# A change to a kernel

A Trainium2 kernel in Tile. Each change is traced through the code before it is run; then its result is given, and at the end why.

## The inputs

The reference program's inputs, by name, type and shape:

~~~text
L0_attn_x: float32 [4, 512, 256]
L0_attn_Wqk: float32 [256, 256]
L0_attn_bqk: float32 [256]
L0_attn_Wv: float32 [256, 256]
L0_attn_bv: float32 [256]
L0_attn_Wu: float32 [256, 256]
L0_attn_bu: float32 [256]
L0_attn_Wo: float32 [256, 256]
L0_attn_bo: float32 [256]
L0_attn_ln_g: float32 [256]
L0_attn_ln_b: float32 [256]
L0_ffn_gate_kernel: float32 [256, 8]
L0_ffn_w0_kernel: float32 [8, 256, 512]
L0_ffn_w1_kernel: float32 [8, 256, 512]
L0_ffn_wo_kernel: float32 [8, 512, 256]
~~~

## The kernel

This version passes the check below.

~~~python
import math
from contextlib import ExitStack
import concourse.bass as bass
import concourse.tile as tile
from concourse import mybir
from concourse._compat import with_exitstack
from concourse.masks import make_identity
F32 = mybir.dt.float32
I32 = mybir.dt.int32
U32 = mybir.dt.uint32
AF = mybir.ActivationFunctionType
ALU = mybir.AluOpType
AX = mybir.AxisListType
PSUM = bass.MemoryType.PSUM
ENGINES = (
    mybir.EngineType.PE, mybir.EngineType.Activation, mybir.EngineType.DVE,
    mybir.EngineType.Pool, mybir.EngineType.SP,
)
P = 128
LN_EPS = 1e-5
GUESS = 0.375**0.2
GUESS_BITS = 0x5F3759DF + round(math.log2(GUESS) * 2**23)
HEAD_DIM = 16
@with_exitstack
def kernel_body(
    ctx: ExitStack,
    tc: tile.TileContext,
    x: bass.AP,
    wqk: bass.AP,
    wv: bass.AP,
    wu: bass.AP,
    wo: bass.AP,
    cols: bass.AP,
    bv: bass.AP,
    bo: bass.AP,
    gate: bass.AP,
    w0: bass.AP,
    w1: bass.AP,
    w2: bass.AP,
    out: bass.AP,
):
    nc = tc.nc
    B, N, E = x.shape
    NE, _, M = w0.shape
    NT = N // P
    EC = E // P
    MC = M // P
    HPC = P // HEAD_DIM
    T = B * N
    TOPK = 2
    FULL = T * TOPK // P
    USUAL = FULL - NE // 2
    EARLY = 2 * N * TOPK // P - NE + 1
    SURE = T * TOPK // P - NE + 1
    REG = T + P
    ROW = E + 4
    OW = MC * E
    const = ctx.enter_context(tc.tile_pool(name="const", bufs=1))
    xpool = ctx.enter_context(tc.tile_pool(name="x", bufs=B))
    carry = ctx.enter_context(tc.tile_pool(name="carry", bufs=2))
    work = ctx.enter_context(tc.tile_pool(name="work", bufs=2))
    small = ctx.enter_context(tc.tile_pool(name="small", bufs=2))
    blk = ctx.enter_context(tc.tile_pool(name="blk", bufs=4))
    dram = ctx.enter_context(tc.tile_pool(name="dram", bufs=1, space=bass.MemoryType.DRAM))
    psum = ctx.enter_context(tc.tile_pool(name="psum", bufs=8, space=PSUM))
    SLOT = NT * E
    AT = {"kT": 0, "tok": 3, "feat": 9, "uT": 12, "kv": 15}
    COUNT = {"kT": 3, "tok": 6, "feat": 3, "uT": 3, "kv": 3}
    arena = const.tile([P, 16, SLOT], F32, name="arena")
    turns = dict.fromkeys(AT, 0)
    def att(tag):
        i = turns[tag] % COUNT[tag]
        turns[tag] += 1
        if tag == "kv":
            return arena[:, AT[tag], bass.ts(i, E)]
        return arena[:, AT[tag] + i, :]
    xg = dram.tile([NE * REG + P, ROW], F32, name="xg")
    y = dram.tile([T + P, E], F32, name="y")
    def load(name, src):
        t = const.tile(list(src.shape), F32, tag=name, name=name)
        nc.sync.dma_start(out=t, in_=src)
        return t
    def load_x(b):
        t = xpool.tile([P, NT, E], F32, tag="x", name=f"x_{b}")
        nc.sync.dma_start(out=t, in_=x[b].rearrange("(t p) e -> p t e", p=P))
        return t
    xs = [load_x(0)]
    wqk_sb = load("wqk", wqk.rearrange("(c p) h -> p c h", p=P))
    cols_sb = load("cols", cols)
    wv_sb = load("wv", wv.rearrange("(c p) h -> p c h", p=P))
    xs.append(load_x(1))
    bv_sb = load("bv", bv.partition_broadcast(P))
    wu_sb = load("wu", wu.rearrange("(c p) h -> p c h", p=P))
    xs.append(load_x(2))
    bo_sb = load("bo", bo.partition_broadcast(P))
    wo_sb = load("wo", wo.rearrange("(c p) h -> p c h", p=P))
    gate_sb = load("gate", gate.rearrange("(c p) e -> p c e", p=P))
    for b in range(3, B):
        xs.append(load_x(b))
    hw_sb = [const.tile([P, NE * OW], F32, name=f"w{i}_sb") for i in range(2)]
    for e in range(NE):
        for i, src in enumerate((w0, w1)):
            nc.sync.dma_start(
                out=hw_sb[i][:, bass.ts(e, OW)].rearrange("p (c m) -> p c m", c=EC),
                in_=src[e].rearrange("(c p) m -> p c m", p=P),
            )
    w2_sb = arena[:, 0:NE, :].rearrange("p e w -> p (e w)")
    staging = [arena[:, 12 + i, :] for i in range(4)]
    def load_w2():
        for e in range(NE):
            nc.sync.dma_start(
                out=arena[:, e, :].rearrange("p (c d) -> p c d", c=MC),
                in_=w2[e].rearrange("(c p) d -> p c d", p=P),
            )
    ident = const.tile([P, P], F32)
    make_identity(nc, ident)
    head_mask = const.tile([P, HPC, HEAD_DIM], F32)
    nc.gpsimd.memset(head_mask, 1.0)
    nc.gpsimd.affine_select(
        out=head_mask, in_=head_mask, compare_op=ALU.is_ge, fill=0.0, base=0,
        pattern=[[-HEAD_DIM, HPC], [0, HEAD_DIM]], channel_multiplier=1,
    )
    nc.gpsimd.affine_select(
        out=head_mask, in_=head_mask, compare_op=ALU.is_ge, fill=0.0, base=HEAD_DIM - 1,
        pattern=[[HEAD_DIM, HPC], [0, HEAD_DIM]], channel_multiplier=-1,
    )
    head_mask = head_mask.rearrange("p h d -> p (h d)")
    upto = const.tile([P, NE, NE], F32)
    nc.gpsimd.memset(upto, 1.0)
    nc.gpsimd.affine_select(
        out=upto, in_=upto, compare_op=ALU.is_ge, fill=0.0, base=0,
        pattern=[[1, NE], [-1, NE]], channel_multiplier=0,
    )
    earlier = const.tile([P, P], F32)
    nc.gpsimd.memset(earlier, 1.0)
    nc.gpsimd.affine_select(
        out=earlier, in_=earlier, compare_op=ALU.is_ge, fill=0.0, base=-1,
        pattern=[[1, P]], channel_multiplier=-1,
    )
    ones = const.tile([P, P], F32)
    nc.gpsimd.memset(ones, 1.0)
    def counting(name, shape, pattern, base=0, per_partition=0, dtype=F32):
        t = const.tile(shape, dtype, name=name)
        nc.gpsimd.iota(
            t, pattern=pattern, base=base, channel_multiplier=per_partition,
            allow_small_or_imprecise_dtypes=True,
        )
        return t
    token_i = counting("token", [P, B * NT], [[P, B * NT]], per_partition=1, dtype=I32)
    spare_i = counting("spare", [P, 1], [[0, 1]], base=T, per_partition=1, dtype=I32)
    experts = counting("experts", [P, NE], [[1, NE]])
    spread = counting("spread", [P, NE], [[REG // P, NE]])
    region = counting("region", [P, NE], [[REG, NE]])
    ends = counting("ends", [1, NE, T // P], [[0, NE], [P, T // P]], base=P)
    ordinal = counting("ordinal", [1, FULL, NE], [[1, FULL], [0, NE]])
    rows = counting("rows", [1, FULL], [[P, FULL]])
    step = const.tile([1, NE], F32, name="step")
    nc.gpsimd.memset(step, float(NE * REG))
    done = const.tile([1, NE], F32, name="done")
    empty = const.tile([P, ROW], F32, name="empty")
    nc.gpsimd.memset(empty, 0.0)
    nc.gpsimd.tensor_copy(empty[:, E + 1 : E + 2].bitcast(I32), spare_i)
    def apart(ins, b):
        for group in ("writes", "reads"):
            tc.declare_no_dep(ins.ins, group=group, reason="other rows of xg")
        tc.add_to_no_dep_group("writes", ins.ins)
        for known in range(b):
            tc.add_to_no_dep_group(f"after {known}", ins.ins)
    apart(nc.sync.dma_start(out=xg[NE * REG : NE * REG + P, :], in_=empty), 0)
    def layernorm(dst, src, b, which):
        mv = small.tile([P, NT, 2], F32, tag="mv", name=f"mv_{which}_{b}")
        for t in range(NT):
            st = small.tile([P, 6], F32, tag="st", name=f"st_{which}_{b}_{t}")
            nc.vector.bn_stats(out=st, in_=src[:, t, :])
            nc.vector.bn_aggr(out=mv[:, t, :], in_=st)
        var = small.tile([P, NT], F32, tag="var", name=f"var_{which}_{b}")
        nc.vector.tensor_scalar(var, mv[:, :, 1], LN_EPS, None, ALU.add)
        rs = small.tile([P, NT], F32, tag="rs", name=f"rs_{which}_{b}")
        nt = small.tile([P, NT], F32, tag="nt", name=f"nt_{which}_{b}")
        nc.vector.tensor_scalar(nt.bitcast(I32), var.bitcast(I32), 1, None, ALU.arith_shift_right)
        nc.vector.tensor_scalar(
            rs.bitcast(I32), nt.bitcast(I32), -1.0, float(GUESS_BITS), ALU.mult, ALU.add
        )
        nc.vector.tensor_tensor(nt, rs, rs, ALU.mult)
        nc.vector.tensor_tensor(nt, nt, var, ALU.mult)
        nc.vector.scalar_tensor_tensor(nt, nt, -1.25 / GUESS**3, nt, ALU.add, ALU.mult)
        nc.vector.scalar_tensor_tensor(rs, nt, 1.875 / GUESS, rs, ALU.add, ALU.mult)
        nc.vector.tensor_tensor(nt, rs, rs, ALU.mult)
        nc.vector.scalar_tensor_tensor(nt, nt, -0.5, var, ALU.mult, ALU.mult)
        nc.vector.scalar_tensor_tensor(rs, nt, 1.5, rs, ALU.add, ALU.mult)
        nc.vector.scalar_tensor_tensor(nt, mv[:, :, 0], -1.0, rs, ALU.mult, ALU.mult)
        for t in range(NT):
            if t % 2:
                nc.scalar.activation(
                    dst[:, t, :], src[:, t, :], AF.Identity, bias=nt[:, t : t + 1], scale=rs[:, t : t + 1]
                )
            else:
                nc.vector.tensor_scalar(
                    dst[:, t, :], src[:, t, :], rs[:, t : t + 1], nt[:, t : t + 1], ALU.mult, ALU.add
                )
    def transposed(src, c, name):
        ps = psum.tile([P, N], F32, tag="a", name=name)
        for t in range(NT):
            nc.tensor.transpose(ps[:, bass.ts(t, P)], src[:, t, bass.ts(c, P)], ident)
        return ps
    def attention(b):
        xb = xs[b]
        xn = att("tok").rearrange("p (t e) -> p t e", t=NT)
        layernorm(xn, xb, b, "1")
        for t in range(NT):
            nc.gpsimd.tensor_tensor(xb[:, t, :], xb[:, t, :], bo_sb, ALU.add)
        yield
        xT = att("feat").rearrange("p (c n) -> p c n", c=EC)
        for c in range(EC):
            nc.scalar.copy(xT[:, c, :], transposed(xn, c, f"xTp_{b}_{c}"))
        yield
        kT = att("kT").rearrange("p (c n) -> p c n", c=EC)
        for c in range(EC):
            ps = psum.tile([P, N], F32, tag="a", name=f"qp_{b}_{c}")
            for k in range(EC):
                nc.tensor.matmul(
                    ps, lhsT=wqk_sb[:, k, bass.ts(c, P)], rhs=xT[:, k, :],
                    start=(k == 0), stop=(k == EC - 1),
                )
            ex = work.tile([P, N], F32, tag="ex", name=f"ex_{b}_{c}", bufs=4)
            nc.scalar.activation(ex, ps, AF.Exp, bias=cols_sb[:, 0, c : c + 1])
            nc.vector.tensor_scalar(ex, ex, 1.0, -1.0, ALU.min, ALU.add)
            nc.vector.scalar_tensor_tensor(
                kT[:, c, :], ps, cols_sb[:, 0, c : c + 1], ex, ALU.add, ALU.max
            )
        yield
        v = att("tok").rearrange("p (t e) -> p t e", t=NT)
        for t0 in range(0, NT, 2):
            ps = psum.tile([P, 2, E], F32, tag="a", name=f"vp_{b}_{t0}")
            for t in range(t0, t0 + 2):
                for k in range(EC):
                    nc.tensor.matmul(
                        ps[:, t - t0, :], lhsT=xT[:, k, bass.ts(t, P)], rhs=wv_sb[:, k, :],
                        start=(k == 0), stop=(k == EC - 1),
                    )
            vz = work.tile([P, 2, E], F32, tag="ex", name=f"vz_{b}_{t0}", bufs=4)
            nc.vector.tensor_tensor(
                vz, ps, bv_sb.unsqueeze(1).to_broadcast([P, 2, E]), ALU.add
            )
            nc.scalar.activation(v[:, t0 : t0 + 2, :], vz, AF.Silu)
        uT = att("uT").rearrange("p (c n) -> p c n", c=EC)
        for c in range(EC):
            ps = psum.tile([P, N], F32, tag="a", name=f"up_{b}_{c}")
            for k in range(EC):
                nc.tensor.matmul(
                    ps, lhsT=wu_sb[:, k, bass.ts(c, P)], rhs=xT[:, k, :],
                    start=(k == 0), stop=(k == EC - 1),
                )
            nc.scalar.activation(uT[:, c, :], ps, AF.Silu, bias=cols_sb[:, 1, c : c + 1])
        yield
        kn = att("tok").rearrange("p (t e) -> p t e", t=NT)
        for t0 in range(0, NT, 2):
            ps = psum.tile([P, 2, E], F32, tag="a", name=f"knp_{b}_{t0}")
            for t in range(t0, t0 + 2):
                for c in range(EC):
                    nc.tensor.transpose(
                        ps[:, t - t0, bass.ts(c, P)], kT[:, c, bass.ts(t, P)], ident
                    )
            nc.vector.tensor_copy(kn[:, t0 : t0 + 2, :], ps)
        yield
        kv = att("kv").rearrange("p (c n) -> p c n", c=EC)
        ps = psum.tile([P, EC, P], F32, tag="a", name=f"kvp_{b}")
        for c in range(EC):
            for t in range(NT):
                nc.tensor.matmul(
                    ps[:, c, :], lhsT=kn[:, t, bass.ts(c, P)], rhs=v[:, t, bass.ts(c, P)],
                    start=(t == 0), stop=(t == NT - 1),
                )
        nc.vector.tensor_tensor(
            kv, ps, head_mask.unsqueeze(1).to_broadcast([P, EC, P]), ALU.mult
        )
        yield
        o = att("tok").rearrange("p (t e) -> p t e", t=NT)
        for t0 in range(0, NT, 2):
            ps = psum.tile([P, 2, E], F32, tag="a", name=f"op_{b}_{t0}")
            for t in range(t0, t0 + 2):
                for c in range(EC):
                    nc.tensor.matmul(
                        ps[:, t - t0, bass.ts(c, P)], lhsT=kT[:, c, bass.ts(t, P)],
                        rhs=kv[:, c, :], start=True, stop=True,
                    )
            nc.scalar.copy(o[:, t0 : t0 + 2, :], ps)
        yield
        layernorm(o, o, b, "2")
        yield
        yT = att("feat").rearrange("p (c n) -> p c n", c=EC)
        for c in range(EC):
            nc.scalar.activation(
                yT[:, c, :], transposed(o, c, f"oTp_{b}_{c}"), AF.Identity,
                bias=cols_sb[:, 3, c : c + 1], scale=cols_sb[:, 2, c : c + 1],
            )
            nc.vector.tensor_tensor(yT[:, c, :], yT[:, c, :], uT[:, c, :], ALU.mult)
        yield
        x1 = xb
        for t0 in range(0, NT, 2):
            ps = psum.tile([P, 2, E], F32, tag="a", name=f"ap_{b}_{t0}")
            for t in range(t0, t0 + 2):
                for c in range(EC):
                    nc.tensor.matmul(
                        ps[:, t - t0, :], lhsT=yT[:, c, bass.ts(t, P)], rhs=wo_sb[:, c, :],
                        start=(c == 0), stop=(c == EC - 1),
                    )
            nc.vector.tensor_tensor(
                x1[:, t0 : t0 + 2, :], ps, xb[:, t0 : t0 + 2, :], ALU.add
            )
        ins = nc.scalar.dma_start(
            out=y[b * N : (b + 1) * N, :].rearrange("(t p) e -> p t e", p=P), in_=x1
        )
        tc.declare_no_dep(ins.ins, group="adds", reason="other rows of y")
        for known in range(b):
            tc.add_to_no_dep_group(f"after {known}", ins.ins)
        yield
        hn = carry.tile([P, NT, TOPK, ROW], F32, tag="hn", name=f"hn_{b}")
        for k in range(TOPK):
            nc.gpsimd.tensor_copy(
                hn[:, :, k, E + 1 : E + 2].bitcast(I32), token_i[:, b * NT : (b + 1) * NT].unsqueeze(2)
            )
            nc.gpsimd.memset(hn[:, :, k, E + 2 : ROW], 0.0)
        layernorm(hn[:, :, 0, 0:E], x1, b, "3")
        for t in range(NT):
            nc.gpsimd.tensor_copy(hn[:, t, 1, 0:E], hn[:, t, 0, 0:E])
        yield
        hT = att("feat").rearrange("p (c n) -> p c n", c=EC)
        for c in range(EC):
            nc.scalar.copy(hT[:, c, :], transposed(hn[:, :, 0, 0:E], c, f"hTp_{b}_{c}"))
        yield
        mask = small.tile([P, NT + 1, NE], F32, tag="mask", name=f"mask_{b}")
        nc.gpsimd.tensor_copy(mask[:, 0, :], state["count"])
        ps = psum.tile([P, NT, NE], F32, tag="a", name=f"lp_{b}")
        for t in range(NT):
            for k in range(EC):
                nc.tensor.matmul(
                    ps[:, t, :], lhsT=hT[:, k, bass.ts(t, P)], rhs=gate_sb[:, k, :],
                    start=(k == 0), stop=(k == EC - 1),
                )
        yield
        best = small.tile([P, NT, 8], F32, tag="best", name=f"best_{b}")
        chosen = small.tile([P, NT, 8], U32, tag="chosen", name=f"chosen_{b}")
        for t in range(NT):
            ins = nc.vector.max(best[:, t, :], ps[:, t, :])
            if b == 2:
                tc.keep_in_program_order(ins)
            nc.vector.max_index(chosen[:, t, :], best[:, t, :], ps[:, t, :])
        four = [P, NT, TOPK, NE]
        sel = small.tile(four, F32, tag="sel", name=f"sel_{b}")
        nc.vector.tensor_tensor(
            sel, chosen[:, :, 0:TOPK].unsqueeze(3).to_broadcast(four),
            experts.unsqueeze(1).unsqueeze(1).to_broadcast(four), ALU.is_equal,
        )
        nc.vector.tensor_tensor(mask[:, 1:, :], sel[:, :, 0, :], sel[:, :, 1, :], ALU.add)
        yield
        pos = psum.tile([P, NT, NE], F32, tag="a", name=f"pos_{b}")
        nc.tensor.matmul(pos, lhsT=earlier, rhs=mask[:, 1:, :], start=True, stop=False)
        for d in range(NT):
            nc.tensor.matmul(
                pos[:, d:, :], lhsT=ones, rhs=mask[:, 0 : NT - d, :], start=False, stop=(d == NT - 1)
            )
        at = small.tile(four, F32, tag="at", name=f"at_{b}")
        nc.vector.tensor_tensor(at, sel, pos.unsqueeze(2).to_broadcast(four), ALU.mult)
        idx_i = small.tile([P, NT, TOPK], I32, tag="idx_i", name=f"idx_i_{b}")
        with nc.allow_low_precision("integers below 2^24"):
            nc.vector.tensor_reduce(idx_i, at, AX.X, ALU.add)
        count = small.tile([P, NE], F32, tag="count", name=f"count_{b}")
        nc.vector.tensor_reduce(count, mask.rearrange("p t e -> p e t"), AX.X, ALU.add)
        state["count"] = count
        two = small.tile([P, NT], F32, tag="two", name=f"two_{b}")
        nc.vector.tensor_tensor(two, best[:, :, 1], best[:, :, 0], ALU.subtract)
        nc.scalar.activation(two, two, AF.Exp)
        sum_ = small.tile([P, NT], F32, tag="sum", name=f"sum_{b}")
        nc.vector.tensor_scalar(sum_, two, 1.0, None, ALU.add)
        nc.vector.reciprocal(hn[:, :, 0, E], sum_)
        nc.vector.tensor_tensor(hn[:, :, 1, E], hn[:, :, 0, E], two, ALU.mult)
        for t in range(NT):
            for k in range(TOPK):
                apart(nc.gpsimd.indirect_dma_start(
                    out=xg[:, :], out_offset=bass.IndirectOffsetOnAxis(ap=idx_i[:, t, k : k + 1], axis=0),
                    in_=hn[:, t, k, :], in_offset=None,
                    bounds_check=NE * REG - 1, oob_is_err=True,
                ), b)
    def total():
        tot = psum.tile([P, NE], F32, tag="a", name="tot")
        nc.tensor.matmul(tot, lhsT=ones, rhs=state["count"], start=True, stop=True)
        return tot
    def last_rows(tot):
        end = const.tile([1, NE], I32, name="end")
        nc.vector.tensor_copy(end, tot[0:1, :])
        first = const.tile([1, NE], I32, name="first")
        nc.vector.tensor_scalar(
            first, end, P.bit_length() - 1, P.bit_length() - 1,
            ALU.arith_shift_right, ALU.logical_shift_left,
        )
        return [(f"last_{e}", B - 1, e, first[:, e : e + 1], None) for e in range(NE)], end
    def pad(end):
        loads, starts = nc.values_load_multi_w_load_instructions(
            end, engines=[mybir.EngineType.SP], min_val=0, max_val=NE * REG,
            skip_runtime_bounds_check_because="a region's start and a count",
        )
        for ins in loads:
            tc.keep_in_program_order(ins)
        for row in starts:
            apart(nc.sync.dma_start(out=xg[bass.ds(row, P), :], in_=empty), B - 1)
    def plan(tot, n, b, name):
        vec = [1, NE]
        def tmp(shape, what):
            return small.tile(shape, F32, tag=what, name=f"{what}_{name}", bufs=1)
        c = tmp(vec, "c")
        nc.vector.tensor_tensor(c, tot[0:1, :], region[0:1], ALU.subtract)
        full = [1, NE, T // P]
        over = tmp(full, "over")
        nc.vector.tensor_tensor(
            over, c.unsqueeze(2).to_broadcast(full), ends, ALU.is_ge
        )
        new = tmp(vec, "new")
        nc.vector.tensor_reduce(new, over, AX.X, ALU.add)
        if b == B - 1:
            nc.vector.tensor_tensor(new, new, done, ALU.subtract)
        sq = tmp([1, NE, NE], "sq")
        nc.vector.tensor_tensor(
            sq, new.unsqueeze(1).to_broadcast([1, NE, NE]), upto[0:1], ALU.mult
        )
        cum = tmp(vec, "cum")
        nc.vector.tensor_reduce(cum, sq, AX.X, ALU.add)
        cumex = tmp(vec, "cumex")
        nc.vector.tensor_tensor(cumex, cum, new, ALU.subtract)
        base = tmp(vec, "base")
        if b == B - 1:
            nc.vector.tensor_tensor(base, done, cumex, ALU.subtract)
            nc.vector.scalar_tensor_tensor(base, base, float(P), region[0:1], ALU.mult, ALU.add)
        else:
            nc.vector.scalar_tensor_tensor(base, cumex, -float(P), region[0:1], ALU.mult, ALU.add)
        nc.vector.tensor_tensor(
            step[:, 0 : NE - 1], base[:, 1:NE], base[:, 0 : NE - 1], ALU.subtract
        )
        grid = [1, n, NE]
        behind = tmp(grid, "behind")
        nc.vector.tensor_tensor(
            behind, ordinal[:, 0:n, :], cum.unsqueeze(1).to_broadcast(grid), ALU.is_ge
        )
        which = tmp([1, n], "which")
        nc.vector.tensor_reduce(which, behind, AX.X, ALU.add)
        nc.vector.tensor_tensor(
            behind, behind, step.unsqueeze(1).to_broadcast(grid), ALU.mult
        )
        first = tmp([1, n], "first")
        nc.vector.tensor_reduce(first, behind, AX.X, ALU.add)
        nc.vector.scalar_tensor_tensor(
            first, first, base[:, 0:1], rows[:, 0:n], ALU.add, ALU.add
        )
        table = const.tile([1, 2, n], I32, name=f"table_{name}")
        ins = nc.vector.tensor_scalar(table[:, 0, :], first, float(NE * REG), None, ALU.min)
        tc.keep_in_program_order(ins)
        ins = nc.vector.tensor_scalar(table[:, 1, :], which, float(NE - 1), float(OW), ALU.min, ALU.mult)
        tc.keep_in_program_order(ins)
        if b == B - 1:
            state["found"] = const.tile([1, 1], I32, name="found")
            nc.vector.tensor_copy(state["found"], cum[:, NE - 1 : NE])
        else:
            nc.vector.tensor_scalar(done, cumex, -1.0, float(n), ALU.mult, ALU.add)
            nc.vector.scalar_tensor_tensor(done, done, 0.0, new, ALU.max, ALU.min)
        return [
            (f"{name}_{j}", b, None, table[0:1, 0, j : j + 1], table[0:1, 1, j : j + 1])
            for j in range(n)
        ]
    def read(entry, most, *engines):
        loads, (value,) = nc.values_load_multi_w_load_instructions(
            entry, engines=list(engines), min_val=0, max_val=most,
            skip_runtime_bounds_check_because="plan() keeps it within them",
        )
        for ins in loads:
            tc.keep_in_program_order(ins)
        return value
    def fetch(block):
        j, b, e, row, place = block
        row = read(row, NE * REG, mybir.EngineType.SP)
        g = blk.tile([P, ROW], F32, tag="g", name=f"g_{j}", bufs=8)
        ins = nc.sync.dma_start(out=g, in_=xg[bass.ds(row, P), :])
        tc.declare_no_dep(ins.ins, group=f"after {b}", reason="rows of batches up to b")
        tc.add_to_no_dep_group("reads", ins.ins)
        return block, g
    def turn(block, g):
        j, b, e, row, place = block
        ps = psum.tile([P, EC, P], F32, tag="a", name=f"gp_{j}")
        for c in range(EC):
            nc.tensor.transpose(ps[:, c, :], g[:, bass.ts(c, P)], ident)
        gT = arena[:, 8, bass.ts(state["turned"] % 4, E)].rearrange("p (c n) -> p c n", c=EC)
        state["turned"] += 1
        nc.scalar.copy(gT, ps)
        if e is not None:
            return block, [sb[:, bass.ts(e, OW)] for sb in hw_sb], g, gT
        at = read(place, (NE - 1) * OW, mybir.EngineType.Activation, mybir.EngineType.DVE)
        w = []
        for i, copy in enumerate((nc.scalar.copy, nc.vector.tensor_copy)):
            w.append(staging[state["staged"] % 4])
            state["staged"] += 1
            copy(w[i], hw_sb[i][:, bass.ds(at, OW)])
        return block, w, g, gT
    def half(i, block, w, g, gT):
        ps = psum.tile([P, MC, P], F32, tag="a", name=f"hp_{block[0]}_{i}")
        for m in range(MC):
            for k in range(EC):
                nc.tensor.matmul(
                    ps[:, m, :], lhsT=w[i][:, bass.ds(k * M + m * P, P)],
                    rhs=gT[:, k, :], start=(k == 0), stop=(k == EC - 1),
                )
        return ps
    def hidden(s, block, w, g, gT):
        ps = half(1, block, w, g, gT)
        it = work.tile([P, MC, P], F32, tag="ex", name=f"it_{block[0]}", bufs=4)
        nc.vector.tensor_tensor(it, s, ps, ALU.mult)
        return block, g, it
    def finish(block, g, it):
        j, b, e, row, place = block
        if e is not None:
            at = e * OW
        else:
            at = read(place, (NE - 1) * OW, mybir.EngineType.PE)
        ps = psum.tile([P, E], F32, tag="a", name=f"eo_{j}")
        for m in range(MC):
            nc.tensor.matmul(
                ps, lhsT=it[:, m, :], rhs=w2_sb[:, bass.ds(at + m * E, E)],
                start=(m == 0), stop=(m == MC - 1),
            )
        ys = blk.tile([P, E], F32, tag="ys", name=f"ys_{j}")
        nc.vector.tensor_scalar(ys, ps, g[:, E : E + 1], None, ALU.mult)
        full = block in held
        if full and block is held[0]:
            nc.gpsimd.dma_start(out=whole, in_=y[0:T, :])
        ins = nc.gpsimd.indirect_dma_start(
            out=whole[:, :] if full else y[:, :], out_offset=bass.IndirectOffsetOnAxis(ap=g[:, E + 1 : E + 2].bitcast(I32), axis=0),
            in_=ys, in_offset=None, bounds_check=(T if full else T + P) - 1, oob_is_err=True, compute_op=ALU.add,
        )
        if full:
            return
        tc.declare_no_dep(ins.ins, group=f"after {b}", reason="tokens of batches up to b")
        tc.add_to_no_dep_group("adds", ins.ins)
    whole = out.rearrange("b n e -> (b n) e")
    fetched, turned, made, held = [], [], [], []
    def advance(block=None):
        if block is not None:
            fetched.append(fetch(block))
        if fetched and (len(fetched) > 1 or block is None):
            turned.append(turn(*fetched.pop(0)))
        block = turned.pop(0) if turned and (len(turned) > 1 or not fetched) else None
        if block:
            s = work.tile([P, MC, P], F32, tag="s", name=f"s_{block[0][0]}")
            nc.scalar.activation(s, half(0, *block), AF.Silu)
        if made:
            finish(*made.pop(0))
        if block:
            made.append(hidden(s, *block))
    state = {"staged": 0, "turned": 0, "count": spread}
    STAGES = 15
    W2_AT = 9
    begin = [0, 4, 8, 12]
    running = [attention(b) for b in range(B)]
    ready = []
    for at in range(max(begin) + STAGES + 1):
        for b in range(B):
            if begin[b] <= at < begin[b] + STAGES:
                next(running[b], None)
        if at == begin[B - 1] + W2_AT:
            load_w2()
        if at == begin[1] + STAGES - 1:
            ready += [None] * 1 + plan(total(), EARLY, 1, "early")
        if at == begin[B - 1] + STAGES:
            tot = total()
            last, end = last_rows(tot)
        if ready:
            block = ready.pop(0)
            if block:
                advance(block)
    for block in ready:
        advance(block)
    pad(end)
    blocks = plan(tot, FULL - EARLY, B - 1, "full")
    held += blocks[: SURE - EARLY]
    rare = blocks[USUAL - EARLY :]
    for block in last + blocks[SURE - EARLY : USUAL - EARLY] + held:
        advance(block)
    while fetched or turned or made:
        advance()
    many = read(state["found"], FULL, *ENGINES)
    with tc.If(many > USUAL - EARLY):
        zero = xpool.tile([P, NT, E], F32, tag="x", name="zero")
        nc.gpsimd.memset(zero, 0.0)
        for b in range(B):
            nc.sync.dma_start(out=y[b * N : (b + 1) * N, :].rearrange("(t p) e -> p t e", p=P), in_=zero)
        for block in rare:
            advance(block)
        while fetched or turned or made:
            advance()
        for b in range(B):
            extra = xpool.tile([P, NT, E], F32, tag="x", name=f"extra_{b}")
            nc.sync.dma_start(out=extra, in_=y[b * N : (b + 1) * N, :].rearrange("(t p) e -> p t e", p=P))
            nc.gpsimd.dma_start(
                out=out[b].rearrange("(t p) e -> p t e", p=P), in_=extra, accum_op=ALU.add
            )
_OUT = ((4, 512, 256), "float32")
def kernel(**inputs):
    import numpy as _np
    import concourse.bacc as _bacc
    import concourse.tile as _tile
    from concourse import mybir as _mybir
    from concourse.bass_utils import run_bass_kernel_spmd as _run
    def given(name):
        return _np.ascontiguousarray(inputs[name])
    laid = {
        "x": given("L0_attn_x"),
        "wqk": given("L0_attn_Wqk"),
        "wv": given("L0_attn_Wv"),
        "wu": given("L0_attn_Wu"),
        "wo": given("L0_attn_Wo"),
        "cols": _np.ascontiguousarray(
            _np.stack(
                [given(n).reshape(-1, 128) for n in ("L0_attn_bqk", "L0_attn_bu", "L0_attn_ln_g", "L0_attn_ln_b")]
            ).transpose(2, 0, 1)
        ),
        "bv": given("L0_attn_bv"),
        "bo": given("L0_attn_bo"),
        "gate": given("L0_ffn_gate_kernel"),
        "w0": given("L0_ffn_w0_kernel"),
        "w1": given("L0_ffn_w1_kernel"),
        "w2": given("L0_ffn_wo_kernel"),
    }
    nc = _bacc.Bacc("TRN2", target_bir_lowering=False, num_devices=1)
    args = [
        nc.dram_tensor(f"in_{n}_dram", a.shape, _mybir.dt.from_np(a.dtype), kind="ExternalInput").ap()
        for n, a in laid.items()
    ]
    args.append(nc.dram_tensor("out_0_dram", _OUT[0], _mybir.dt.from_np(_np.dtype(_OUT[1])), kind="ExternalOutput").ap())
    with _tile.TileContext(nc) as tc:
        kernel_body(tc, *args)
    r = _run(nc, [{f"in_{n}_dram": a for n, a in laid.items()}], core_ids=[0])
    return r.results[0]["out_0_dram"]
~~~

## The check

Each version is built for the chip and then run in the instruction-level simulator with its race detector on. The run must end, and the outputs must be finite and agree with the reference within bounds. A version can fail by a data race, a semaphore race, a deadlock, NaN or inf, wrong values, a read of memory that it has not written, or a refusal by the build. The simulator fills memory that was never written with NaN and refuses most reads of bytes that still belong to an earlier tile. Tile gives a tile its slot at its first write; tiles of one tag take their slots in the order in which the code first writes them, while other ready work may be reordered; a deadlock over slots is found when the kernel is built. The race detector takes semaphore waits and drains, with what follows from them, as order. Queue order serves between TensorE's matmuls and transposes, except in the row-tile case below; on another engine it does not order a compute instruction's write after an earlier compute instruction's read, whatever the distance. It also counts as data races, when nothing orders them, two engines on one PSUM bank and 32-partition quadrant, reads included; two matmuls from different row tiles of one tiling mode into one bank and quadrant; and two Pool instructions in which different Q7 cores both read or both write the same 16 partitions, the cores being counted from each operand's start partition. A wait on an engine's compute instruction covers its earlier compute instructions. Most reads of SBUF or PSUM bytes last written under another tensor's name are refused, padding included.

## Change 1, to the kernel above

~~~diff
--- before.py
+++ after.py
@@ -267,10 +267,13 @@
         ps = psum.tile([P, EC, P], F32, tag="a", name=f"kvp_{b}")
         for c in range(EC):
             for t in range(NT):
-                nc.tensor.matmul(
-                    ps[:, c, :], lhsT=kn[:, t, bass.ts(c, P)], rhs=v[:, t, bass.ts(c, P)],
-                    start=(t == 0), stop=(t == NT - 1),
-                )
+                for j in range(P // 32):
+                    here = bass.ds(c * P + j * 32, 32)
+                    nc.tensor.matmul(
+                        ps[j * 32 : (j + 1) * 32, c, j * 32 : (j + 1) * 32],
+                        lhsT=kn[:, t, here], rhs=v[:, t, here],
+                        start=(t == 0), stop=(t == NT - 1), tile_position=(0, j * 32),
+                    )
         nc.vector.tensor_tensor(
             kv, ps, head_mask.unsqueeze(1).to_broadcast([P, EC, P]), ALU.mult
         )
@@ -342,9 +345,7 @@
         best = small.tile([P, NT, 8], F32, tag="best", name=f"best_{b}")
         chosen = small.tile([P, NT, 8], U32, tag="chosen", name=f"chosen_{b}")
         for t in range(NT):
-            ins = nc.vector.max(best[:, t, :], ps[:, t, :])
-            if b == 2:
-                tc.keep_in_program_order(ins)
+            nc.vector.max(best[:, t, :], ps[:, t, :])
             nc.vector.max_index(chosen[:, t, :], best[:, t, :], ps[:, t, :])
         four = [P, NT, TOPK, NE]
         sel = small.tile(four, F32, tag="sel", name=f"sel_{b}")
@@ -452,10 +453,8 @@
             first, first, base[:, 0:1], rows[:, 0:n], ALU.add, ALU.add
         )
         table = const.tile([1, 2, n], I32, name=f"table_{name}")
-        ins = nc.vector.tensor_scalar(table[:, 0, :], first, float(NE * REG), None, ALU.min)
-        tc.keep_in_program_order(ins)
-        ins = nc.vector.tensor_scalar(table[:, 1, :], which, float(NE - 1), float(OW), ALU.min, ALU.mult)
-        tc.keep_in_program_order(ins)
+        nc.vector.tensor_scalar(table[:, 0, :], first, float(NE * REG), None, ALU.min)
+        nc.vector.tensor_scalar(table[:, 1, :], which, float(NE - 1), float(OW), ALU.min, ALU.mult)
         if b == B - 1:
             state["found"] = const.tile([1, 1], I32, name="found")
             nc.vector.tensor_copy(state["found"], cum[:, NE - 1 : NE])
@@ -565,7 +564,7 @@
                 next(running[b], None)
         if at == begin[B - 1] + W2_AT:
             load_w2()
-        if at == begin[1] + STAGES - 1:
+        if at == begin[1] + STAGES:
             ready += [None] * 1 + plan(total(), EARLY, 1, "early")
         if at == begin[B - 1] + STAGES:
             tot = total()
~~~

### Trace

**Step 1. The hunks in order.**
- kv product: one [128,128] matmul per (c, t) becomes four matmuls. Each has K=128 and M=N=32, writes `ps[j*32:(j+1)*32, c, j*32:(j+1)*32]`, and sits at `tile_position=(0, j*32)`. It touches the PSUM tile `kvp_{b}` (tag "a", 8 slots), `kn`, `v` and then `kv`.
- Top-2 selection: `keep_in_program_order` is dropped from `max` for b == 2. Tiles are `best`, `chosen` and `lp_b`.
- `plan`: the same call is dropped from the two writes of `table`.
- Main loop: the early plan moves from `at == begin[1] + STAGES - 1` (18) to `at == begin[1] + STAGES` (19).

**Step 2. Legality of the new matmuls.** With j=0: lhsT is `kn[:, t, ds(c*128, 32)]`, shape [128,32]; rhs is `v` over the same columns, [128,32]; out is 32 partitions by 32 columns. With j=3, c=1: columns start at 128+96=224 and end at 256, exactly E. The output starts at partition 96. All rows are used, so the row position is 0, and the column position 32j equals the output's start partition. The Trainium skill's tensor engine page (TensorE: Matmul & The Clock Gate) requires exactly that match. The operands are fp32 in SBUF and the output is fp32 in PSUM. Nothing here gives the build a reason to refuse.

**Step 3. Do the four column tiles race or spoil each other's accumulation?** All four write one bank, [128, 2, 128] fp32 = 1024 bytes per partition, but in different quadrants. They share a single row tile, so the rule on different row tiles does not apply. As for the start flag, at c=0, t=0 it clears the bank's bits in quadrant j only. For t=1..3 the same quadrant and columns accumulate with start False. At c=1, t=0 the start clears quadrant j's bits again, but group c=0 ended at t=3 and its data stays. The PSUM page gives the cleared region as bank by written quadrants, so interleaving j inside t is harmless. The diagonal blocks get correct sums.

**Step 4. Which bytes of `ps` are written?** Take c=0:
- partitions 0-31 get columns 0-31;
- partitions 32-63 get columns 32-63;
- partitions 64-95 get columns 64-95;
- partitions 96-127 get columns 96-127.

For c=1 the pattern repeats in the second group of 128 columns. Each partition therefore has 32 of 128 columns per c, 64 of 256 in total. The other 192 fp32 words per partition are named by no matmul. Partition 0, c=0, columns 32-127 are an example.

**Step 5. Which bytes are read?** The next line is unchanged: `nc.vector.tensor_tensor(kv, ps, head_mask.unsqueeze(1).to_broadcast([P, EC, P]), ALU.mult)`. Its input is the whole of `ps`, [128, 2, 128], all 256 columns on every partition. The question is whether anything else fills the off-diagonal words first. Between the allocation `ps = psum.tile([P, EC, P], ... name=f"kvp_{b}")` and the multiply, the code has only the matmul loop: no memset, no zero matmul. A start flag clears bits, not data, and writes nothing outside its output. The off-diagonal words are read unwritten.

**Step 6. Does the mask rescue it?** `head_mask` keeps blocks of `HEAD_DIM` = 16, so the off-diagonal 32-blocks are multiplied by 0.0. The arithmetic would give zero for finite stale data, but the bytes are still read, and NaN times 0 would be NaN. The mask acts after the read, so it closes nothing.

**Step 7. What lies in those words at the first kv product?** Tag "a" has 8 slots. Batch 0 writes before it: xTp 2, qp 2, vp 2, up 2, knp 2, which is 10 tiles. Batch 1 also starts at at=4 with stage 0 (layernorm, no PSUM tile), and at at=5 batch 0's stage 5 comes first in the b loop. `kvp_0` is thus the 11th tile in the tag's write order. All 8 slots have been used, so its slot is a recycled one. Earlier tiles such as `qp_0_0` have shape [P, N] = 512 columns and fill the bank; the [P, 2, E] tiles do the same. The unwritten 192 words hold data written under an earlier tile's name, and reading them is refused rather than yielding NaN.

**Step 8. Loss of program order on `max`.** `max` writes `best[:, t, :]`, `max_index` reads it and `ps`, and `sel` reads `chosen`. These are tracked tile accesses, so the data edges remain without the removed call. `lp_b` is released only after both readers. What remains is a choice of issue time.

**Step 9. Loss of program order on `table`.** `read(row, ...)` loads `table[0:1, 0, j]` after the two writes, a tracked read after write. The loads in `read` keep their own `keep_in_program_order`. Because the table writes may move but must precede the loads, the values are intact.

**Step 10. The early plan at 19.** Batch 1's last segment (index 14) runs at 4+14=18 and sets `state["count"]`. Batch 2 reaches its own at 22. At 19 `total()` still sees `count_1`, and batch 2's `mask` reads `count_1` at stage 12, at=20. The scatters of batch 1 are traced before the fetches, so "after 1" still means batches 0 and 1.

With 8 experts EARLY is 16-8+1 = 9. The None is popped at 19, blocks at 20 to 27 make eight, and the ninth goes through `for block in ready: advance(block)` before `pad(end)`. No block is lost.

**Step 11. Arena reuse under the shift.** The first `turn` moves from 20 to 21. Batch 3 reads `uT` (arena 12) and `o` last at stage 8, at=20. Staging at 12 and gT at arena 8 are written after that in code order. `load_w2` at 21 precedes the first `finish`, now at 23. The shift loosens these uses.

**Step 12. Weighing.** The shift and the dropped ordering calls leave the data edges in place. The kv multiply reads three quarters of a PSUM tile that no instruction wrote, on every schedule, in batch 0 already. Since the slot is recycled, the expected first failure is a refused read of another tile's bytes. `kvp_0` does not get a fresh slot.

Verdict before the run: it reads memory that it has not written, or goes out of bounds (chance of passing: 3 in 100).

### Result

The version read memory that it had not written, or went out of bounds.

~~~text
RuntimeError: Attempt to read data for psum tensor kvp_0_295 (id: 11) accessed memory that's potentially conflicting with
  - qp_0_0_210 (line 219, id: 3)
~~~

## Trying a fix

Steps 5 and 7 found it: `kvp_0_295` (id 11), the eleventh tag "a" tile, sits in the slot of `qp_0_0_210` (id 3), eight earlier. The repair must read only written blocks yet leave zeros elsewhere in `kv`, which `rhs=kv[:, c, :]` reads whole.

~~~diff
--- before.py
+++ after.py
@@ -275,7 +275,11 @@
                         start=(t == 0), stop=(t == NT - 1), tile_position=(0, j * 32),
                     )
-        nc.vector.tensor_tensor(
-            kv, ps, head_mask.unsqueeze(1).to_broadcast([P, EC, P]), ALU.mult
-        )
+        nc.gpsimd.memset(kv, 0.0)
+        for j in range(P // 32):
+            own = slice(j * 32, (j + 1) * 32)
+            nc.vector.tensor_tensor(
+                kv[own, :, own], ps[own, :, own],
+                head_mask[own, own].unsqueeze(1).to_broadcast([32, EC, 32]), ALU.mult,
+            )
         yield
         o = att("tok").rearrange("p (t e) -> p t e", t=NT)
~~~

Each multiply reads exactly the 32 by 32 blocks that its column tile wrote, and the 16-wide heads never cross those blocks. The memset supplies the remaining zeros in all three `kv` slots, with tracked edges to old readers and to the new writes. No space is added. The remaining risk is the schedule: the dropped ordering calls and the early plan at 19 have not been exercised past batch 0. Chance of passing: 77 in 100.

The patched version passed the check.

The run confirms the cause: with each multiply confined to a block that a matmul wrote, and a memset for the rest of `kv`, the whole check passes; the patched version was not run on a chip. The patch cures the fault and keeps the 32-wide column tiles. It gives up the single multiply per batch for a memset and four multiplies. The dropped ordering calls and the later early plan passed with it, but no run tested either alone.

## Why change 1 failed

The deciding rule is the check's: most reads of bytes that still belong to an earlier tile are refused, this VectorE multiply's among them, whatever the arithmetic does with them afterwards. Before the change, each [128,128] matmul wrote all 128 columns of its `c` on every partition, so the multiply over the whole tile read only written words, and `head_mask` zeroed real products.

On a chip the failing version should still give right values (not run). The first eight tiles fill every bank with finite values, a start flag clears bits and not data by the skill's PSUM page, and `head_mask` multiplies the stale words by 0.0. Only the checker objects.

The trace in hindsight. Steps 4 and 5 decided it by setting 64 written words per partition against 256 read, and they hold. Step 7 holds too, and so foresaw a refused read instead of NaN. Step 10 takes "8 experts" from outside the printed code, since `NE` comes from `w0.shape`; nothing in the finding rests on it. The patched version keeps the dropped `keep_in_program_order` calls and the plan at `begin[1] + STAGES`, and passed with all of them together, so steps 8 to 11 were right in the simulator that they bring no failure. It also keeps the 32-wide column tiles of steps 2 and 3, whose sums now ran to the end and agreed with the reference.

To carry over. When a full-tile matmul is cut into diagonal blocks, count the words written on each partition against the words the evacuating instruction reads. Under this check, a mask of zeros applied in that same instruction does not excuse reading the unwritten ones.
